# Causal rotary attention and eight-expert feed-forward stages over 4096 tokens

A Trainium2 kernel in raw Bass for eight cores, and a series of changes to it. Each change is traced through the code, then its result is given.

The attention stage walks eight chunks of 512 queries and eight head pairs per chunk, with `pair_steps(c)` key blocks for each pair. Tensor writes scores into `s_ps`, scalar turns them into `P` with `Exp`, and `weigh` accumulates values and row sums in `o_ps`; vector copies the result out and multiplies it by the sums' reciprocals, which travel through DRAM on the sync queue. Between these steps the engines draw pieces from the same `stream(c)`, which carries projections, rotary turns, output projections, the second normalisation and gate scores, at the pace that `fill_due` sets. Explicit semaphores order the engines: `_pv` counts weighed steps, `_axD` and `_axE` hand PSUM banks over, and parity pairs such as `_xr0` and `_xr1` count the DMAs of double-buffered tiles. A feed-forward stage then routes tokens to eight experts behind a fence of final counts.

## The inputs

The reference program's inputs, by name, type and shape, before any split over the cores:

~~~text
L0_attn_x: float32 [8, 4096, 1024]
L0_attn_wq: float32 [1024, 1024]
L0_attn_bq: float32 [1024]
L0_attn_wk: float32 [1024, 1024]
L0_attn_bk: float32 [1024]
L0_attn_wv: float32 [1024, 1024]
L0_attn_bv: float32 [1024]
L0_attn_wo: float32 [1024, 1024]
L0_attn_bo: float32 [1024]
L0_ffn_gate_w: float32 [8, 1024]
L0_ffn_w1: float32 [8, 1024, 4096]
L0_ffn_w2: float32 [8, 4096, 1024]
~~~

## The kernel

This version passes the check below. Parts that the changes do not touch are left out, as marked.

~~~python
import numpy as np
from contextlib import ExitStack
from itertools import chain, count
import concourse.bass as bass
import concourse.mybir as mybir
from concourse.bass import IndirectOffsetOnAxis
from concourse.bass_utils import run_bass_kernel_spmd
F32 = mybir.dt.float32
BF16 = mybir.dt.bfloat16
U32 = mybir.dt.uint32
I32 = mybir.dt.int32
ALU = mybir.AluOpType
AF = mybir.ActivationFunctionType
AX = mybir.AxisListType.X
S_LEN, D, H, DH, E, FF = 4096, 1024, 16, 64, 8, 4096
NT = S_LEN // 128
NCORES = 8
CAP = 1024
SEARCH = 15
def host_consts():
    c = {}
    c["ident"] = np.eye(128, dtype=np.float32)
# ... lines 23 to 46 left out
CONST_SPECS = {
# ... lines 48 to 53 left out
FFN_COUNTS = {
# ... lines 55 to 62 left out
    "_w2A": 1024, "_w2B": 1024,
}
ATTN_SEMS = (
    "_wq", "_wk", "_wv", "_wo", "_bl", "_xl0", "_xl1", "_xl2", "_cs0", "_cs1", "_xn", "_axD",
    "_axE0", "_axE1", "_axE2", "_axE3", "_axE4", "_axE5", "_rt", "_vone", "_rp", "_vr", "_xt0", "_xt1", "_qt0", "_qt1", "_kt0", "_kt1", "_ks0", "_ks1", "_vs0", "_vs1", "_kl0", "_kl1", "_vl0", "_vl1",
    "_qk", "_ex", "_pv", "_mk", "_oE", "_rS0", "_rS1", "_rc", "_rd0", "_rd1", "_bc", "_nm",
    "_xr0", "_xr1", "_x2v", "_xs0", "_xs1", "_n2", "_ns0", "_ns1", "_nt0", "_nt1", "_gs",
)
NP = 4
def pair_steps(c):
    return 4 * (c + 1)
def first_step(gp):
    c, p = gp // 8, gp % 8
    return 16 * c * (c + 1) + p * pair_steps(c)
def stream(c):
# ... lines 78 to 101 left out
                yield "stats", t, 0
                yield "out", t + 1, 0
                yield "root", t, 0
                if j == 3:
                    yield "gate", t - 1, 0
                yield "out", t + 1, 1
    else:
        for t in range(4 * co, 4 * co + 4):
            yield "out", t, 0
            if t > 4 * co:
                yield "root", t - 1, 0
                yield "apply", t - 1, 0
            elif c == 8:
                yield "root", t - 1, 0
                yield "apply", t - 1, 0
            yield "out", t, 1
            yield "stats", t, 0
            if t > 4 * co or c == 8:
                yield "gate", t - 1, 0
    if c == 8:
        yield from (("root", 31, 0), ("apply", 31, 0), ("gate", 31, 0))
UNIT_PIECES = {"proj": 9, "out": 9, "gate": 1, "pause": 1}
UNITS = [event for c in range(-1, 9) for event in stream(c) if event[0] in ("proj", "out", "gate")]
UNIT_BANK = [u % 6 if u < 24 else u % 2 for u in range(len(UNITS))]
UNIT_TURN = [UNIT_BANK[:u].count(b) for u, b in enumerate(UNIT_BANK)]
def copies_on_scalar(c):
    return c <= 1
def sums_on_gpsimd(c):
    return c <= 0
PIECES = [sum(UNIT_PIECES.get(kind, 0) for kind, _i, _part in stream(c)) for c in range(8)]
AHEAD = [40, 40, 40, 40, 40, 40, 0, 0]
AHEAD_FIRST = 24
def fill_due(c, t):
    steps = 8 * pair_steps(c)
    first = sum(PIECES[:c]) + (AHEAD[c - 1] if c >= 1 else AHEAD_FIRST)
    last = sum(PIECES[:c + 1]) + AHEAD[c]
    begin = 3 * steps // 8 if c == 7 else 0
    length = steps - begin - (10 if c >= 6 else 0)
    early = 5 if c == 7 else 0
    if t < begin:
        return first + min(early, (t + 1) * early // (steps // 4))
    return first + max(early, min(last - first, early + (t + 1 - begin) * (last - first - early) // length))
def units_through(i):
    return UNITS.index(("proj", i, 5)) + 1
# ... lines 146 to 152 left out
def keys_ready(c):
    return next(t for t in range(8 * pair_steps(c)) if fill_due(c, t) >= sum(PIECES[:c]) + keys_stored(c))
def build_program():
    nc = bass.Bass("TRN2", target_bir_lowering=False)
    x_in = nc.dram_tensor("x", [S_LEN, D], F32, kind="ExternalInput").ap()
    wqkvo = {m: nc.dram_tensor(m, [128, 8 * D], F32, kind="ExternalInput").ap()
             for m in ("wq", "wk", "wv", "wo")}
    bqkvo = {m: nc.dram_tensor(m, [1, D], F32, kind="ExternalInput").ap()
             for m in ("bq", "bk", "bv", "bo")}
    gate_wT = nc.dram_tensor("gate_wT", [D, E], F32, kind="ExternalInput").ap()
    w1 = nc.dram_tensor("w1", [E * 16, 128, 2048], F32, kind="ExternalInput").ap()
    w2 = nc.dram_tensor("w2", [E * 16, 128, 2048], F32, kind="ExternalInput").ap()
    cdram = {k: nc.dram_tensor("c_" + k, sh, dt, kind="ExternalInput").ap()
             for k, (sh, dt, _) in CONST_SPECS.items()}
    cdram["cos_t"] = nc.dram_tensor("c_cos_t", [S_LEN, 32], F32, kind="ExternalInput").ap()
    cdram["sin_t"] = nc.dram_tensor("c_sin_t", [S_LEN, 32], F32, kind="ExternalInput").ap()
    cdram["tokval"] = nc.dram_tensor("c_tokval", [128, NT * E * 2], F32, kind="ExternalInput").ap()
    out = nc.dram_tensor("out", [S_LEN, D], F32, kind="ExternalOutput").ap()
    x_res = nc.dram_tensor("x_res", [S_LEN, D], F32, kind="Internal").ap()
    xn_sp = nc.dram_tensor("xn_sp", [S_LEN, D], BF16, kind="Internal").ap()
    wbf = nc.dram_tensor("wbf", [4, 128, 8 * D], BF16, kind="Internal").ap()
    kT_d = nc.dram_tensor("kT_d", [8, 128, S_LEN], BF16, kind="Internal").ap()
    v_d = nc.dram_tensor("v_d", [8, 128, NT, 130], BF16, kind="Internal").ap()
    rl_d = nc.dram_tensor("rl_d", [2, 2, 512], F32, kind="Internal").ap()
    es = ExitStack()
    block = es.enter_context(nc.Block())
    def semaphores(stage, names):
        return {n: es.enter_context(nc.semaphore(stage + n)) for n in names}
    G = semaphores("", ("c_ld", "c_ldg", "wbf"))
    csb = {}
    for k, (sh, dt, sbdt) in CONST_SPECS.items():
        csb[k] = es.enter_context(nc.sbuf_tensor("s_" + k, sh, sbdt))
    csb["gateT"] = es.enter_context(nc.sbuf_tensor("s_gateT", [128, 64], BF16))
    def _(sync):
        for k, (sh, dt, sbdt) in CONST_SPECS.items():
            if sbdt == dt:
                sync.dma_start(out=csb[k][:], in_=cdram[k]).then_inc(G["c_ld"], 16)
    block.sync(_)
    def _(gp):
        for k, (sh, dt, sbdt) in CONST_SPECS.items():
            if sbdt != dt:
                gp.dma_start(out=csb[k][:], in_=cdram[k]).then_inc(G["c_ldg"], 16)
        gp.dma_start(out=csb["gateT"][:].rearrange("p (c e) -> p c e", c=8),
                     in_=gate_wT.rearrange("(c p) e -> p c e", p=128)).then_inc(G["c_ldg"], 16)
    block.gpsimd(_)
    C_LDG = 16 * sum(sbdt != dt for _s, dt, sbdt in CONST_SPECS.values())
    C_LD = 16 * len(CONST_SPECS) - C_LDG
    C_LDG += 16
    scores = es.enter_context(nc.sbuf_tensor("s_scores", [128, 256], F32))
    def emit_ffn(t, run, S, src, target, copy_in, fence, scored):
        ffn = ExitStack()
        sb = lambda name, sh, dt: ffn.enter_context(nc.sbuf_tensor(t + name, sh, dt))
        ps = lambda name, sh, dt: ffn.enter_context(nc.psum_tensor(t + name, sh, dt))
        at = {name: run * per_run for name, per_run in FFN_COUNTS.items()}
        def wait_stage(eng):
            for sem, value in fence:
                eng.wait_ge(sem, value)
        xin_st = sb("_xin", [128, 8 * D], BF16)
        xinT = sb("_xinT", [128, 8 * 1024], BF16)
# ... lines 212 to 227 left out
        sbe = lambda name, sh, dt: early.enter_context(nc.sbuf_tensor(t + name, sh, dt))
# ... lines 229 to 271 left out
        def _(sync):
            wait_stage(sync)
            for i in range(0 if scored else NT):
                if i >= 4:
                    sync.wait_ge(S["_xn"], at["_xn"] + i - 3)
                sync.dma_start(out=xb[i % 4][:], in_=src[i * 128:(i + 1) * 128, :]).then_inc(S[f"_ldx{i % 4}"], 16)
                if i >= 4:
                    k = i - 4
                    sync.dma_start(out=xn_sp[k * 128:(k + 1) * 128, :], in_=xnb[k % 3][:]).then_inc(S[f"_xst{k % 3}"], 16)
            for k in range(NT if scored else NT - 4, NT):
                sync.wait_ge(S["_xn"], at["_xn"] + k + 1)
                sync.dma_start(out=xn_sp[k * 128:(k + 1) * 128, :], in_=xnb[k % 3][:]).then_inc(S[f"_xst{k % 3}"], 16)
            if copy_in:
                for k in range(8):
                    if k >= 4:
                        sync.wait_ge(S["_hp"], at["_hp"] + 6 * (k - 3))
                    sync.dma_start(out=target[k * 512:(k + 1) * 512, :], in_=src[k * 512:(k + 1) * 512, :]).then_inc(S["_ini"], 16)
            for e in range(1, E):
                sync.wait_ge(S["_gat"], at["_gat"] + 128 * (e + 1))
                sync.wait_ge(S["_hp"], at["_hp"] + 32 * e)
                for j in range(8):
                    sync.dma_start_transpose(out=xinT[:].rearrange("p (c t) -> p c t", c=8)[:, :, j * 128:(j + 1) * 128],
                                             in_=xin_st[:, j * D:(j + 1) * D]).then_inc(S["_xt"], 16)
        block.sync(_)
        def _(s):
            wait_stage(s)
            s.wait_ge(G["c_ld"], C_LD)
            for i in range(0 if scored else NT + 1):
                if i < NT:
                    s.wait_ge(S["_var"], at["_var"] + i + 1)
                    s.activation(out=sd[i % 2][:], in_=mv[i % 2][:, 1:2], func=AF.Sqrt, bias=csb["eps"][:]).then_inc(S["_sd"], 1)
                if i >= 1:
                    k = i - 1
                    s.wait_ge(S["_trD"], at["_trD"] + k + 1)
                    if k >= 2:
                        s.wait_ge(S["_gts"], at["_gts"] + k - 1)
                    s.copy(out=xnT[k % 2][:], in_=ln_tr[k % 2]).then_inc(S["_trE"], 1)
            s.wait_ge(S["_sx"], at["_sx"] + 1)
            s.activation(out=prob[:], in_=prob[:], func=AF.Exp).then_inc(S["_ex"], 1)
        block.scalar(_)
        def _(v):
# ... lines 313 to 318 left out
            for i in range(0 if scored else NT + 1):
                if i < NT:
# ... lines 321 to 324 left out
                    if i >= 2:
                        v.wait_ge(S["_sd"], at["_sd"] + i - 1)
                    v.bn_aggr(out=mv[i % 2][:], in_=bst[i % 2][:])
                    v.drain().then_inc(S["_var"], 1)
                if i >= 1:
                    k = i - 1
                    v.wait_ge(S["_sd"], at["_sd"] + k + 1)
                    v.reciprocal(out=rs[k % 2][:], in_=sd[k % 2][:])
                    if k >= 3:
# ... lines 334 to 433 left out
        def _(gp):
            wait_stage(gp)
            gp.dma_start(out=tvs[:], in_=cdram["tokval"]).then_inc(S["_tv"], 16)
# ... lines 437 to 471 left out
        def _(gp):
            def load_w1(n):
                gp.dma_start(out=w1sb[n % 6][:], in_=w1[n]).then_inc(S[f"_w1l{n % 6}"], 16)
            def load_w2(half, e, k):
                gp.dma_start(out=w2sb[half][:, k * 2048:(k + 1) * 2048], in_=w2[16 * e + 8 * half + k]).then_inc(S["_w2A" if half == 0 else "_w2B"], 16)
            def gather(e):
                gp.wait_ge(S["_ls"], at["_ls"] + e + 1)
# ... lines 479 to 531 left out
        def _(tn):
# ... lines 533 to 549 left out
            for e in range(E):
# ... lines 551 to 567 left out
                for half in range(2):
                    tn.wait_ge(S["_w2A" if half == 0 else "_w2B"], at["_w2A"] + 128 * (e + 1))
                    for j in range(8):
                        n = 16 * e + 8 * half + j
# ... lines 572 to 580 left out
        def _(s):
            def untangle(j):
                s.wait_ge(S["_xiD"], at["_xiD"] + j + 1)
                s.copy(out=xinT[:].rearrange("p (c t) -> p c t", c=8)[:, :, j * 128:(j + 1) * 128],
                       in_=xi_tr[j % 2].rearrange("p (c t) -> p c t", c=8)).then_inc(S["_xiE"], 1)
            for j in range(8):
                untangle(j)
            for e in range(E):
                for fc in range(32):
                    s.wait_ge(S["_hp"], at["_hp"] + 32 * e + fc + 1)
                    s.activation(out=hsb[:, fc * 1024:(fc + 1) * 1024], in_=h_ps[fc % 2].ap()[:], func=AF.Gelu).then_inc(S["_gel"], 1)
        block.scalar(_)
        def _(v):
# ... lines 594 to 626 left out
            for e in range(E):
                if e + 1 < E:
                    make_list(e + 1)
                for half in range(2):
                    for j in range(8):
# ... lines 632 to 635 left out
                        v.tensor_scalar(out=ysb[n % 4][:], in0=y_ps[j % 2].ap()[:], scalar1=gts[e % 2][:, j:j + 1], scalar2=None,
                                        op0=ALU.mult).then_inc(S["_yev"], 1)
        block.vector(_)
        ffn.close()
        return [(S[f"_sca{s4}"], at[f"_sca{s4}"] + 512) for s4 in range(4)]
    def emit_attn(t, fence, weights_free):
        att = ExitStack()
        sb = lambda name, sh, dt: att.enter_context(nc.sbuf_tensor(t + name, sh, dt))
        ps = lambda name, sh, dt: att.enter_context(nc.psum_tensor(t + name, sh, dt))
        S = semaphores(t, ATTN_SEMS)
        def wait_stage(eng):
            for sem, value in fence:
                eng.wait_ge(sem, value)
        w_sb = {m: sb("_" + m, [128, 8 * D], BF16) for m in ("wq", "wk", "wv", "wo")}
        brow = sb("_brow", [4, D], BF16)
        kbuf = [sb(f"_kb{i}", [128, S_LEN], BF16) for i in range(2)]
        vbuf = [sb(f"_vb{i}", [128, NT * 130], BF16) for i in range(2)]
        QT = [sb(f"_QT{i}", [128, 8 * 512], BF16) for i in range(2)]
        OT = [sb(f"_OT{i}", [128, 8 * 512], BF16) for i in range(2)]
# ... lines 655 to 666 left out
        P = [sb(f"_P{i}", [128, 1024], BF16) for i in range(NP)]
        oU = [sb(f"_oU{i}", [65, 512], F32) for i in range(4)]
        bc = sb("_bcr", [64, 1024], F32)
        R = [sb(f"_R{i}", [128, 8], F32) for i in range(2)]
# ... lines 671 to 673 left out
        bst = sb("_bst", [128, 12], F32)
        mv = sb("_mv", [128, 2], F32)
        nw = sb("_nw", [128, 5], F32)
        mv2 = sb("_mv2", [128, 2], F32)
        nw2 = sb("_nw2", [128, 5], F32)
        x2s = [x2t[i % 2] for i in range(28)] + [xb[0], xb[1], xb[2], x2t[0]]
        x1_loaded = [(f"_xr{i % 2}", 16 * (i // 2 + 1)) for i in range(28)] + [("_xl0", 192), ("_xl1", 192), ("_xl2", 176), ("_xr0", 240)]
        xn2s = [xn2] * 28 + [xnb[0], xnb[1], qkb[0][0], qkb[0][1]]
        xnT2s = [xnT2] * 28 + [xnT[0], xnT[1], kst[0], kst[1]]
        s_ps = [ps(f"_s{i}", [128, 1024], F32) for i in range(2)]
        o_ps = [ps(f"_o{i}", [128, 512], F32) for i in range(2)]
        ax_ps = [ps(f"_ax{i}", [128, 512], F32) for i in range(2)]
        banks = [ax_ps[0].ap(), ax_ps[1].ap()] + [s_ps[i // 2].ap()[:, i % 2 * 512:i % 2 * 512 + 512] for i in range(4)]
        def axf(u):
            return banks[UNIT_BANK[u]]
        def bank_free(u):
            return S[f"_axE{UNIT_BANK[u]}"]
        def load_kv(eng, gp):
            c, p, b = gp // 8, gp % 8, gp % 2
            if gp >= 2:
                eng.wait_ge(S["_pv"], first_step(gp - 1))
            if p == 0:
                for par in range(2):
                    eng.wait_ge(S[f"_ks{par}"], 32 * (c + 1))
                    eng.wait_ge(S[f"_vs{par}"], 32 * (c + 1))
            keys = 512 * (c + 1)
            eng.dma_start(out=kbuf[b][:, 0:keys], in_=kT_d[p][:, 0:keys]).then_inc(S[f"_kl{b}"], 16)
            eng.dma_start(out=vbuf[b][:, 0:4 * (c + 1) * 130], in_=v_d[p][:, 0:4 * (c + 1), :].rearrange("p t v -> p (t v)")).then_inc(S[f"_vl{b}"], 16)
        def _(sync):
            sync.wait_ge(*weights_free)
            sync.wait_ge(G["wbf"], 256)
            for r, m in enumerate(("wq", "wk", "wv", "wo")):
                sync.dma_start(out=w_sb[m][:], in_=wbf[r]).then_inc(S["_" + m], 16)
            wait_stage(sync)
            def load_x(i):
                if i < NT:
                    if i >= 3:
                        sync.wait_ge(S["_xn"], i - 2)
                    sync.dma_start(out=xb[i % 3][:], in_=x_res[i * 128:(i + 1) * 128, :]).then_inc(S[f"_xl{i % 3}"], 16)
            def load_angles(k):
                if k < 16:
                    if k >= 2:
                        sync.wait_ge(S["_rp"], 8 * (k - 1))
                    for tab, name in ((cosb, "cos_t"), (sinb, "sin_t")):
                        sync.dma_start(out=tab[k % 2][:].rearrange("p (i c) -> p i c", i=2),
                                       in_=cdram[name][k * 256:(k + 1) * 256, :].rearrange("(i p) c -> p i c", p=128)).then_inc(S[f"_cs{k % 2}"], 16)
            def store_v(i):
                sync.wait_ge(S["_vr"], 2 * (i + 1))
                sync.dma_start(out=v_d[:, :, i, :].rearrange("c p v -> p c v"),
                               in_=vst[i % 2][:].rearrange("p (c v) -> p c v", c=8)).then_inc(S[f"_vs{i % 2}"], 16)
            def turn_x(i):
                if i < NT:
# ... lines 726 to 729 left out
            def turn_q(i):
                ca, j = i // 4, i % 4
                sync.wait_ge(S["_rp"], 4 * i + 2)
                if ca >= 2:
                    sync.wait_ge(S["_qk"], first_step(8 * (ca - 1)))
                sync.dma_start_transpose(out=QT[ca % 2][:].rearrange("p (c s) -> p c s", c=8)[:, :, j * 128:(j + 1) * 128],
                                         in_=qkb[0][i % 2][:]).then_inc(S[f"_qt{i % 2}"], 16)
            def turn_k(i):
                sync.wait_ge(S["_rp"], 4 * i + 4)
                if i >= 2:
                    sync.wait_ge(S[f"_ks{i % 2}"], 16 * (i // 2))
                sync.dma_start_transpose(out=kst[i % 2][:].rearrange("p (c s) -> p c s", c=8), in_=qkb[1][i % 2][:]).then_inc(S[f"_kt{i % 2}"], 16)
            def store_k(i):
                sync.wait_ge(S[f"_kt{i % 2}"], 16 * (i // 2 + 1))
                sync.dma_start(out=kT_d[:, :, i * 128:(i + 1) * 128].rearrange("c p s -> p c s"),
                               in_=kst[i % 2][:].rearrange("p (c s) -> p c s", c=8)).then_inc(S[f"_ks{i % 2}"], 16)
            def load_x1(i):
                if i < 2:
                    sync.wait_ge(S["_rp"], 32)
                elif i in (28, 29, 30):
                    sync.wait_ge(S["_xn"], NT)
                else:
                    before = i - 2 if i < 28 else 26
                    sync.wait_ge(S["_n2"], before + 1)
                    sync.wait_ge(S[f"_xs{before % 2}"], 16 * (before // 2 + 1))
                sync.dma_start(out=x2s[i][:], in_=x_res[i * 128:(i + 1) * 128, :]).then_inc(S[x1_loaded[i][0]], 16)
            def store_x2(i):
                sync.wait_ge(S["_x2v"], 2 * (i + 1))
                sync.dma_start(out=out[i * 128:(i + 1) * 128, :], in_=x2s[i][:]).then_inc(S[f"_xs{i % 2}"], 16)
            def turn_x2(i):
                sync.wait_ge(S["_n2"], i + 1)
                if i < 28:
                    sync.wait_ge(S["_gs"], i)
                elif i < 30:
                    sync.wait_ge(S["_axD"], units_through(NT - 1))
                else:
                    sync.wait_ge(S[f"_ks{i % 2}"], 256)
                sync.dma_start_transpose(out=xnT2s[i][:].rearrange("p (c s) -> p c s", c=8), in_=xn2s[i][:]).then_inc(S[f"_nt{i % 2}"], 16)
                sync.dma_start(out=xn_sp[i * 128:(i + 1) * 128, :], in_=xn2s[i][:]).then_inc(S[f"_ns{i % 2}"], 16)
            def fill(c):
                if c == 7:
                    for i in (28, 29, 30):
                        load_x1(i)
                for kind, i, part in stream(c):
                    if kind == "proj":
                        if part == 0:
                            load_x(i + 3)
                            turn_x(i + 1)
                            if i % 4 >= 1:
                                store_v(i - 1)
                                store_k(i - 1)
                            if i % 2 == 1:
                                load_angles(i // 2 + 1)
                            if i in (8, 9):
                                load_x1(i - 8)
                        for p in range(9):
                            if (part, p) == (2, 4):
                                turn_q(i)
                            if (part, p) == (4, 6):
                                turn_k(i)
                            yield
                    elif kind == "out":
                        for p in range(9):
                            if i % 4 == 2 and (part, p) == (0, 5) and c < 7:
                                store_v(4 * c + 7)
                                store_k(4 * c + 7)
                            yield
                        if part == 1:
                            store_x2(i)
                    elif kind == "apply":
                        turn_x2(i)
                        if i + 2 < 28:
                            load_x1(i + 2)
                        elif i == 26:
                            load_x1(31)
                    elif kind in ("gate", "pause"):
                        yield
                if c < 1:
                    store_v(4 * c + 7)
                    store_k(4 * c + 7)
            def sums_out(gp):
                b = gp % 2
                for h in range(2):
                    sync.wait_ge(S["_oE"], 2 * gp + h + 1)
                    sync.dma_start(out=R[b][:, 4 * h:4 * h + 4], in_=oU[2 * b + h][64:65, :]).then_inc(S[f"_rS{b}"], 16)
            def shares_out(gp):
                sync.wait_ge(S["_rc"], gp + 1)
                sync.dma_start(out=rl_d[gp % 2].rearrange("h (p j) -> p h j", j=4),
                               in_=Rr[gp % 2][:].rearrange("p (h j) -> p h j", h=2)).then_inc(S[f"_rd{gp % 2}"], 16)
            def shares_back(gp):
                sync.wait_ge(S[f"_rd{gp % 2}"], 16 * (gp // 2 + 1))
                sync.dma_start(out=bc[:], in_=rl_d[gp % 2].rearrange("h q -> (h q)").unsqueeze(0).to_broadcast([64, 1024])).then_inc(S["_bc"], 16)
            load_x(0)
            load_x(1)
            load_x(2)
            load_angles(0)
            turn_x(0)
            for _x in fill(-1):
                pass
            load_kv(sync, 0)
            pieces, done = chain.from_iterable(fill(c) for c in range(8)), 0
            for c in range(8):
                for p in range(8):
                    gp = 8 * c + p
                    for k in range(pair_steps(c)):
                        if k == 0 and gp >= 2:
                            shares_back(gp - 2)
                        if k == 1 and p < 7 and c == 7:
                            load_kv(sync, gp + 1)
                        if k == 2 and gp >= 1:
                            sums_out(gp - 1)
                        due = fill_due(c, p * pair_steps(c) + k) + 1
                        for done in range(done + 1, due + 1):
                            next(pieces, None)
                        if p == 7 and c < 7 and k == max(2, keys_ready(c) - 7 * pair_steps(c)):
                            load_kv(sync, gp + 1)
                        if k == pair_steps(c) - 1 and gp >= 1:
                            shares_out(gp - 1)
            for _x in pieces:
                pass
            shares_back(62)
            sums_out(63)
            shares_out(63)
            shares_back(63)
            for _x in fill(8):
                pass
        block.sync(_)
        def _(gp_):
            wait_stage(gp_)
            for r, m in enumerate(("bq", "bk", "bv", "bo")):
                gp_.dma_start(out=brow[r:r + 1, :], in_=bqkvo[m]).then_inc(S["_bl"], 16)
            zero = gp_.to_reg(0.0)
            def fill(c):
                for kind, i, part in stream(c):
                    for _p in range(8):
                        yield
                    m, half = part // 2, part % 2
                    if m < 2:
                        r = 4 * i + part
                        gp_.wait_ge(S["_rt"], r + 1)
                        if i >= 2 and half == 0:
                            gp_.wait_ge(S[f"_{'qk'[m]}t{i % 2}"], 16 * (i // 2))
                        gp_.tensor_tensor(out=qkb[m][i % 2][:, half * 512:(half + 1) * 512], in0=t1[r % 2], in1=t2[r % 2],
                                          op=ALU.add).then_inc(S["_rp"], 1)
                    yield
            def mask(g, k):
# ... lines 876 to 894 left out
        def _(s):
            wait_stage(s)
            units = count()
            def fill(c):
                for kind, i, part in stream(c):
                    if kind in ("proj", "out"):
                        for _p in range(8):
                            yield
                        u = next(units)
                        if kind == "proj" and part >= 4:
                            s.wait_ge(S["_axD"], u + 1)
                            if i >= 2:
                                s.wait_ge(S[f"_vs{i % 2}"], 16 * (i // 2))
                            s.copy(out=vst[i % 2][:].rearrange("p (h f) -> p h f", f=65)[:, 8 * (part - 4):8 * (part - 4) + 8, 0:64],
                                   in_=axf(u).rearrange("p (h f) -> p h f", f=64)).then_inc(bank_free(u), 1)
                            s.drain().then_inc(S["_vr"], 1)
                        yield
                    elif kind == "gate":
                        next(units)
                        yield
            s.wait_ge(S["_vone"], 1)
            for _x in fill(-1):
                pass
            pieces, done = chain.from_iterable(fill(c) for c in range(8) if copies_on_scalar(c)), 0
            for c in range(8):
                for p in range(8):
                    gp = 8 * c + p
                    for k in range(pair_steps(c)):
                        g = first_step(gp) + k
                        q0 = 128 * k if k < 4 else 0
                        s.wait_ge(S["_qk"], g + 1)
                        if g >= NP:
                            s.wait_ge(S["_pv"], g - NP + 1)
                        s.activation(out=P[g % NP][:].rearrange("p (h q) -> p h q", h=2)[:, :, q0:512],
                                     in_=s_ps[g % 2].ap().rearrange("p (h q) -> p h q", h=2)[:, :, q0:512],
                                     func=AF.Exp, scale=0.125).then_inc(S["_ex"], 1)
                        if k == 2 and p < 7 and c < 7:
                            load_kv(s, gp + 1)
                        due = fill_due(c, p * pair_steps(c) + k)
                        for done in range(done + 1, due + 1):
                            next(pieces, None)
        block.scalar(_)
        def _(tn):
            wait_stage(tn)
            units = count()
            def project(i, m, half):
                u = next(units)
                if UNIT_TURN[u] > 0:
# ... lines 943 to 953 left out
                yield
            def out_project(co, j, half):
                u = next(units)
                tn.wait_ge(bank_free(u), UNIT_TURN[u])
                if co == 0:
                    tn.wait_ge(S["_wo"], 16)
                for p in range(8):
                    tn.wait_ge(S["_nm"], 8 * co + p + 1)
                    tn.matmul(axf(u), OT[co % 2][:, p * 512 + j * 128:p * 512 + (j + 1) * 128],
                              w_sb["wo"][:, p * D + half * 512:p * D + half * 512 + 512], start=(p == 0), stop=False)
                    yield
                tn.matmul(axf(u), csb["sel4"][:, 3 * 128:4 * 128], brow[:, half * 512:(half + 1) * 512],
                          start=False, stop=True).then_inc(S["_axD"], 1)
                yield
            def gate(i):
                u = next(units)
                tn.wait_ge(bank_free(u), UNIT_TURN[u])
                tn.wait_ge(S[f"_nt{i % 2}"], 16 * (i // 2 + 1))
                for dc in range(8):
                    inst = tn.matmul(axf(u)[:, 0:8], xnT2s[i][:, dc * 128:(dc + 1) * 128], csb["gateT"][:, dc * 8:(dc + 1) * 8],
                                     start=(dc == 0), stop=(dc == 7))
                inst.then_inc(S["_axD"], 1)
                yield
            def fill(c):
                for kind, i, part in stream(c):
                    if kind == "proj":
                        if part == 0:
                            tn.wait_ge(S[f"_xt{i % 2}"], 16 * (i // 2 + 1))
                        yield from project(i, ("wq", "wk", "wv")[part // 2], part % 2)
                    elif kind == "out":
                        yield from out_project(i // 4, i % 4, part)
                    elif kind == "gate":
                        yield from gate(i)
                    elif kind == "pause":
                        yield
            def score(gp, k):
                c, p = gp // 8, gp % 8
                g = first_step(gp) + k
                kb = 4 * c + k if k < 4 else k - 4
                q0 = 128 * k if k < 4 else 0
                if k == 0:
                    tn.wait_ge(S[f"_kl{gp % 2}"], 16 * (gp // 2 + 1))
                    if p == 0:
                        for par in range(2):
                            tn.wait_ge(S[f"_qt{par}"], 32 * (c + 1))
                if g >= 2:
                    tn.wait_ge(S["_ex"], g - 1)
                else:
                    for b in (2 * g + 2, 2 * g + 3):
                        tn.wait_ge(S[f"_axE{b}"], 4)
                for h in range(2):
                    inst = tn.matmul(s_ps[g % 2].ap()[:, h * 512 + q0:(h + 1) * 512],
                                     kbuf[gp % 2][64 * h:64 * h + 64, kb * 128:(kb + 1) * 128],
                                     QT[c % 2][64 * h:64 * h + 64, p * 512 + q0:(p + 1) * 512], start=True, stop=True)
                inst.then_inc(S["_qk"], 1)
            def weigh(gp, k):
                c = gp // 8
                g = first_step(gp) + k
                kb = 4 * c + k if k < 4 else k - 4
                q0 = 128 * k if k < 4 else 0
                if k == 0:
                    tn.wait_ge(S[f"_vl{gp % 2}"], 16 * (gp // 2 + 1))
                if k < 4:
                    tn.wait_ge(S["_mk"], 4 * gp + k + 1)
                else:
                    tn.wait_ge(S["_ex"], g + 1)
                for h in range(2):
                    if k == 0 and gp >= 1:
                        tn.wait_ge(S["_oE"], 2 * gp - 1 + h)
                    inst = tn.matmul(o_ps[h].ap()[0:65, q0:512], vbuf[gp % 2][:, kb * 130 + 65 * h:kb * 130 + 65 * h + 65],
                                     P[g % NP][:, h * 512 + q0:(h + 1) * 512], start=(k == 0), stop=(k == pair_steps(c) - 1))
                inst.then_inc(S["_pv"], 1)
            for _x in fill(-1):
                pass
            pieces, done = chain.from_iterable(fill(c) for c in range(8)), 0
            for done in range(1, AHEAD_FIRST + 1):
                next(pieces)
            for c in range(8):
                for p in range(8):
                    gp = 8 * c + p
                    for k in range(pair_steps(c)):
                        score(gp, k)
                        if k > 3:
                            weigh(gp, k - 2)
                        elif k == 3:
                            weigh(gp, 0)
                        elif k < 2 and gp >= 1:
                            weigh(gp - 1, pair_steps((gp - 1) // 8) - 2 + k)
                        due = fill_due(c, p * pair_steps(c) + k)
                        for done in range(done + 1, due + 1):
                            next(pieces, None)
                        if k == 3:
                            weigh(gp, 1)
            for _x in pieces:
                pass
            weigh(63, 30)
            weigh(63, 31)
            for _x in fill(8):
                pass
        block.tensor(_)
        def _(v):
            wait_stage(v)
            units = count()
            def ln_stats(i):
                if i < NT:
# ... lines 1059 to 1063 left out
                    v.drain()
            def root(mean_var, work):
                ve, half_ve, y, z, w = (work[:, k:k + 1] for k in range(5))
                v.tensor_scalar(out=ve, in0=mean_var[:, 1:2], scalar1=1e-5, scalar2=None, op0=ALU.add)
                v.drain()
                v.tensor_scalar(out=z.bitcast(I32), in0=ve.bitcast(I32), scalar1=1, scalar2=None, op0=ALU.logical_shift_right)
                v.tensor_scalar(out=half_ve, in0=ve, scalar1=-0.5, scalar2=None, op0=ALU.mult)
                v.drain()
                v.tensor_scalar(out=y.bitcast(I32), in0=z.bitcast(I32), scalar1=-1.0, scalar2=float(0x5f3759df), op0=ALU.mult, op1=ALU.add)
                for _r in range(3):
                    v.drain()
                    v.tensor_scalar(out=w, in0=y, scalar1=y, scalar2=half_ve, op0=ALU.mult, op1=ALU.mult)
                    v.drain()
                    v.tensor_scalar(out=y, in0=w, scalar1=1.5, scalar2=y, op0=ALU.add, op1=ALU.mult)
                v.drain()
            def ln_root(i):
                if i < NT:
                    root(mv, nw)
            def ln_apply(i):
                if i < NT:
                    if i >= 2:
                        v.wait_ge(S[f"_xt{i % 2}"], 16 * (i // 2))
                    v.tensor_scalar(out=xnb[i % 2][:], in0=xb[i % 3][:], scalar1=mv[:, 0:1], scalar2=nw[:, 2:3],
                                    op0=ALU.subtract, op1=ALU.mult).then_inc(S["_xn"], 1)
            def rotate(c, u, i, m, half):
                k, j = i // 2, i % 2
# ... lines 1090 to 1101 left out
                if sums_on_gpsimd(c) and r >= 2:
                    v.wait_ge(S["_rp"], r - 1)
                elif not sums_on_gpsimd(c) and r == 32:
                    v.wait_ge(S["_rp"], 32)
                v.wait_ge(S["_axD"], u + 1)
                v.tensor_tensor(out=t1[n].rearrange("p (h f) -> p h f", f=32), in0=axf(u).rearrange("p (h f) -> p h f", f=32),
                                in1=cos.to_broadcast([128, 16, 32]), op=ALU.mult)
                v.tensor_tensor(out=b[:, :, 0, :], in0=a[:, :, 1, :], in1=nsin[:].unsqueeze(1).to_broadcast([128, 8, 32]), op=ALU.mult)
                v.tensor_tensor(out=b[:, :, 1, :], in0=a[:, :, 0, :], in1=sin.to_broadcast([128, 8, 32]), op=ALU.mult).then_inc(bank_free(u), 1)
                v.drain().then_inc(S["_rt"], 1)
                if not sums_on_gpsimd(c):
                    if half == 0:
                        v.wait_ge(S[f"_{'qk'[m]}t{i % 2}"], 16 * (i // 2))
                    v.tensor_tensor(out=qkb[m][i % 2][:, half * 512:(half + 1) * 512], in0=t1[n], in1=t2[n],
                                    op=ALU.add).then_inc(S["_rp"], 1)
            def add_residual(i, half):
                u = next(units)
                v.wait_ge(S["_axD"], u + 1)
                if half == 0:
                    v.wait_ge(S[x1_loaded[i][0]], x1_loaded[i][1])
                x2 = x2s[i][:, half * 512:(half + 1) * 512]
                v.tensor_tensor(out=x2, in0=x2, in1=axf(u), op=ALU.add).then_inc(bank_free(u), 1)
                v.drain().then_inc(S["_x2v"], 1)
            def ln2_stats(i):
                v.bn_stats(out=bst[:, 0:6], in_=x2s[i][:, 0:512])
                v.bn_stats(out=bst[:, 6:12], in_=x2s[i][:, 512:1024])
                v.drain()
                v.bn_aggr(out=mv2[:], in_=bst[:])
                v.drain()
            def ln2_apply(i):
                if 1 <= i < 28:
                    v.wait_ge(S[f"_nt{(i - 1) % 2}"], 16 * ((i - 1) // 2 + 1))
                    v.wait_ge(S[f"_ns{(i - 1) % 2}"], 16 * ((i - 1) // 2 + 1))
                elif i >= 28:
                    v.wait_ge(S[f"_{'xq'[i // 30]}t{i % 2}"], 256)
                v.tensor_scalar(out=xn2s[i][:], in0=x2s[i][:], scalar1=mv2[:, 0:1], scalar2=nw2[:, 2:3],
                                op0=ALU.subtract, op1=ALU.mult).then_inc(S["_n2"], 1)
            def take_scores(i):
                u = next(units)
                v.wait_ge(S["_axD"], u + 1)
                v.tensor_copy(scores[:, i * 8:(i + 1) * 8], axf(u)[:, 0:8]).then_inc(bank_free(u), 1)
                v.drain().then_inc(S["_gs"], 1)
            def fill(c):
                for kind, i, part in stream(c):
                    if kind == "proj":
                        for _p in range(8):
                            yield
                        u = next(units)
                        if part < 4:
                            rotate(c, u, i, part // 2, part % 2)
                        elif not copies_on_scalar(c):
                            v.wait_ge(S["_axD"], u + 1)
                            v.wait_ge(S[f"_vs{i % 2}"], 16 * (i // 2))
                            v.tensor_copy(vst[i % 2][:].rearrange("p (h f) -> p h f", f=65)[:, 8 * (part - 4):8 * (part - 4) + 8, 0:64],
                                          axf(u).rearrange("p (h f) -> p h f", f=64)).then_inc(bank_free(u), 1)
                            v.drain().then_inc(S["_vr"], 1)
                        if part == 1:
                            ln_stats(i + 2)
                        elif part == 2:
                            ln_root(i + 2)
                        elif part == 4:
                            ln_apply(i + 2)
                        yield
                    elif kind == "out":
                        for _p in range(8):
                            yield
                        add_residual(i, part)
                        yield
                    elif kind == "stats":
                        ln2_stats(i)
                    elif kind == "root":
                        root(mv2, nw2)
                    elif kind == "apply":
                        ln2_apply(i)
                    elif kind == "gate":
                        take_scores(i)
                        yield
                    elif kind == "pause":
                        yield
            def take(gp):
                v.wait_ge(S["_pv"], first_step(gp) + pair_steps(gp // 8))
                for h in range(2):
                    v.tensor_copy(oU[2 * (gp % 2) + h][:], o_ps[h].ap()[0:65, :]).then_inc(S["_oE"], 1)
            def invert(gp):
                v.wait_ge(S[f"_rS{gp % 2}"], 32 * (gp // 2 + 1))
                v.reciprocal(out=Rr[gp % 2][:], in_=R[gp % 2][:]).then_inc(S["_rc"], 1)
            def share(gp):
                c, p = gp // 8, gp % 8
                v.wait_ge(S["_bc"], 16 * (gp + 1))
                v.drain()
                for h in range(2):
                    inst = v.tensor_tensor(out=OT[c % 2][64 * h:64 * h + 64, p * 512:(p + 1) * 512], in0=oU[2 * (gp % 2) + h][0:64, :],
                                           in1=bc[:, h * 512:(h + 1) * 512], op=ALU.mult)
                inst.then_inc(S["_nm"], 1)
# ... lines 1196 to 1219 left out
                            if gp >= 1:
                                invert(gp - 1)
            for _x in pieces:
                pass
            take(63)
            share(62)
            v.drain()
            invert(63)
            share(63)
            for _x in fill(8):
                pass
        block.vector(_)
        att.close()
        return [(S["_xs0"], 256), (S["_xs1"], 256), (S["_ns0"], 256), (S["_ns1"], 256), (S["_gs"], NT)]
    ffn_sems = semaphores("f", FFN_COUNTS)
# ... lines 1235 to 1237 left out
    def _(sync):
        for sem, value in done3:
            sync.wait_ge(sem, value)
# ... lines 1241 to 1276 left out
~~~

## The check

Each version is built for the chip and then run in the instruction-level simulator with its race detector on. The run must end, and the outputs must be finite and agree with the reference within bounds. A version can fail by a data race (a PSUM bank conflict among them), a semaphore race, a deadlock, NaN or inf, wrong values, a read of memory that it has not written, or a refusal by the build. The simulator fills memory that was never written with NaN and refuses most reads of bytes that still belong to an earlier tile.

## Change 1, to the kernel above

~~~diff
--- before.py
+++ after.py
@@ -807,6 +807,17 @@
                 if c < 1:
                     store_v(4 * c + 7)
                     store_k(4 * c + 7)
+            def load_kv(gp):
+                c, p, b = gp // 8, gp % 8, gp % 2
+                if gp >= 2:
+                    sync.wait_ge(S["_pv"], first_step(gp - 1))
+                if p == 0:
+                    for par in range(2):
+                        sync.wait_ge(S[f"_ks{par}"], 32 * (c + 1))
+                        sync.wait_ge(S[f"_vs{par}"], 32 * (c + 1))
+                keys = 512 * (c + 1)
+                sync.dma_start(out=kbuf[b][:, 0:keys], in_=kT_d[p][:, 0:keys]).then_inc(S[f"_kl{b}"], 16)
+                sync.dma_start(out=vbuf[b][:, 0:4 * (c + 1) * 130], in_=v_d[p][:, 0:4 * (c + 1), :].rearrange("p t v -> p (t v)")).then_inc(S[f"_vl{b}"], 16)
             def sums_out(gp):
                 b = gp % 2
                 for h in range(2):
@@ -826,7 +837,7 @@
             turn_x(0)
             for _x in fill(-1):
                 pass
-            load_kv(sync, 0)
+            load_kv(0)
             pieces, done = chain.from_iterable(fill(c) for c in range(8)), 0
             for c in range(8):
                 for p in range(8):
@@ -834,15 +845,15 @@
                     for k in range(pair_steps(c)):
                         if k == 0 and gp >= 2:
                             shares_back(gp - 2)
-                        if k == 1 and p < 7 and c == 7:
-                            load_kv(sync, gp + 1)
+                        if k == 1 and p < 7:
+                            load_kv(gp + 1)
                         if k == 2 and gp >= 1:
                             sums_out(gp - 1)
                         due = fill_due(c, p * pair_steps(c) + k) + 1
                         for done in range(done + 1, due + 1):
                             next(pieces, None)
                         if p == 7 and c < 7 and k == max(2, keys_ready(c) - 7 * pair_steps(c)):
-                            load_kv(sync, gp + 1)
+                            load_kv(gp + 1)
                         if k == pair_steps(c) - 1 and gp >= 1:
                             shares_out(gp - 1)
             for _x in pieces:
@@ -928,8 +939,6 @@
                         s.activation(out=P[g % NP][:].rearrange("p (h q) -> p h q", h=2)[:, :, q0:512],
                                      in_=s_ps[g % 2].ap().rearrange("p (h q) -> p h q", h=2)[:, :, q0:512],
                                      func=AF.Exp, scale=0.125).then_inc(S["_ex"], 1)
-                        if k == 2 and p < 7 and c < 7:
-                            load_kv(s, gp + 1)
                         due = fill_due(c, p * pair_steps(c) + k)
                         for done in range(done + 1, due + 1):
                             next(pieces, None)
@@ -1033,17 +1042,15 @@
                     gp = 8 * c + p
                     for k in range(pair_steps(c)):
                         score(gp, k)
-                        if k > 3:
+                        if k > 2:
                             weigh(gp, k - 2)
-                        elif k == 3:
-                            weigh(gp, 0)
                         elif k < 2 and gp >= 1:
                             weigh(gp - 1, pair_steps((gp - 1) // 8) - 2 + k)
                         due = fill_due(c, p * pair_steps(c) + k)
                         for done in range(done + 1, due + 1):
                             next(pieces, None)
-                        if k == 3:
-                            weigh(gp, 1)
+                        if k == 2:
+                            weigh(gp, 0)
             for _x in pieces:
                 pass
             weigh(63, 30)
~~~

The change issues every `load_kv` from the sync queue, at `k == 1` within a chunk, and moves `weigh(gp, 0)` to the end of step 2 and `weigh(gp, 1)` ahead of step 3's fill. Two things are to be checked: whether sync's `_pv` wait in `load_kv(gp + 1)` holds back nothing the tensor engine needs to satisfy it, and whether `weigh(gp, 0)`'s `_oE` wait depends on no later tensor work.

Tensor raises `_pv` once per `weigh`, so `first_step(gp)`, which `load_kv(gp + 1)` awaits, counts all weighs of pairs up to gp - 1. The last two are issued at steps 0 and 1 of pair gp, ahead of step 1's fill. By then tensor has drawn the `fill_due` pieces of step 0, and sync has drawn one more before `k == 1`; pair gp's keys went out during pair gp - 1. What sync holds back is fill that tensor draws behind those two weighs and, from `sums_out(gp - 1)` on, a chain that starts from `take(gp - 1)`, which waits for the same `_pv` count. So the wait withholds nothing that tensor needs, and the count also frees `kbuf[b]` and `vbuf[b]`.

`weigh(gp, 0)` waits for `_oE` at 2gp - 1 and 2gp, the two copies of `take(gp - 1)`. Their `_pv` count was issued at step 1. Between the old and the new place lies only `score(gp, 3)`, and `take` waits for `_pv` alone. `weigh(gp, 1)` follows at step 3, and `k - 2` and the two calls after the pair's last step cover the rest, so each step is weighed once, step 0 first.

Verdict: it passes the check.

Result: the version passed the check.

## Change 2, to the kernel above

~~~diff
--- before.py
+++ after.py
@@ -1033,10 +1033,8 @@
                     gp = 8 * c + p
                     for k in range(pair_steps(c)):
                         score(gp, k)
-                        if k > 3:
+                        if k > 2:
                             weigh(gp, k - 2)
-                        elif k == 3:
-                            weigh(gp, 0)
                         elif k < 2 and gp >= 1:
                             weigh(gp - 1, pair_steps((gp - 1) // 8) - 2 + k)
                         due = fill_due(c, p * pair_steps(c) + k)
~~~

The change lowers the threshold for `weigh(gp, k - 2)` in the tensor loop from `k > 3` to `k > 2` and removes the `elif k == 3` branch. Two things are to be checked: whether each step of a pair is weighed exactly once, beginning with the `start=True` matmul into `o_ps`, and whether each `_pv` count still means that the matching `P` buffer has been read.

At k = 3 the widened branch calls `weigh(gp, 1)`, since 3 - 2 = 1. The line `if k == 3:` below the fill still calls `weigh(gp, 1)`, and the only call of `weigh(gp, 0)` is gone. Step 1 is weighed twice and step 0 never, so no matmul into `o_ps` has `start=True`. Each pair still adds 4(c + 1) to `_pv`, but the count of 1 that releases the `Exp` of step 4 now stands for `P[1]`, not `P[0]`.

In `weigh`, the wait on `S[f"_vl{gp % 2}"]` stands under `if k == 0`, so tensor now never waits for a value load. The first value matmul is `weigh(0, 1)`: it waits for `_mk` and reads `vbuf[0]`, which sync's DMA fills and only `_vl0` reports. `_kl0`, awaited by the score, belongs to the key DMA, and the Trainium skill's page "DMA: Bandwidth & Descriptors" says completion is not FIFO per issuing engine. The read races the load. The missing start and `_oE` waits spoil `o_ps` too, but that matmul reads its operand before it writes a result.

Verdict: it fails with a data race.

Result: the version failed with a data race.

~~~text
RaceCondition: Single-core race (core 0)
READ(c_vb0) without proper synchronization with prior op WRITE(c_vb0) that updates c_vl0 to 16, but this READ only waited on c_vl0 >= 0. The prior op is SDMA packets on HWDGE queue of SP (qSPDynamicHW) engines 0,1,2,3,4,5,6,7,8,9,10,11,12,13,14,15 (#170 on engine 0).
Prior Instruction I-12910 :  SP DMACopy out=[dt.bfloat16@c_vb0_set:[[4160, 128], [1, 520]]] in=[dt.bfloat16@v_d_set:[[4160, 128], [1, 520]]] queue=qSPDynamicHW mode=Copy oob_is_err=True cce_op=AluOpType.bypass single_packet=False ant_dge_precooked=True  update:S[c_vl0]+=16
[cut]
~~~

## Change 3, on top of change 1

This one passes the check and is taken as given; a later change starts from it.

~~~diff
--- before.py
+++ after.py
@@ -688,17 +688,6 @@
             return banks[UNIT_BANK[u]]
         def bank_free(u):
             return S[f"_axE{UNIT_BANK[u]}"]
-        def load_kv(eng, gp):
-            c, p, b = gp // 8, gp % 8, gp % 2
-            if gp >= 2:
-                eng.wait_ge(S["_pv"], first_step(gp - 1))
-            if p == 0:
-                for par in range(2):
-                    eng.wait_ge(S[f"_ks{par}"], 32 * (c + 1))
-                    eng.wait_ge(S[f"_vs{par}"], 32 * (c + 1))
-            keys = 512 * (c + 1)
-            eng.dma_start(out=kbuf[b][:, 0:keys], in_=kT_d[p][:, 0:keys]).then_inc(S[f"_kl{b}"], 16)
-            eng.dma_start(out=vbuf[b][:, 0:4 * (c + 1) * 130], in_=v_d[p][:, 0:4 * (c + 1), :].rearrange("p t v -> p (t v)")).then_inc(S[f"_vl{b}"], 16)
         def _(sync):
             sync.wait_ge(*weights_free)
             sync.wait_ge(G["wbf"], 256)
~~~

## Change 4, on top of change 3

~~~diff
--- before.py
+++ after.py
@@ -677,7 +677,6 @@
         mv2 = sb("_mv2", [128, 2], F32)
         nw2 = sb("_nw2", [128, 5], F32)
         x2s = [x2t[i % 2] for i in range(28)] + [xb[0], xb[1], xb[2], x2t[0]]
-        x1_loaded = [(f"_xr{i % 2}", 16 * (i // 2 + 1)) for i in range(28)] + [("_xl0", 192), ("_xl1", 192), ("_xl2", 176), ("_xr0", 240)]
         xn2s = [xn2] * 28 + [xnb[0], xnb[1], qkb[0][0], qkb[0][1]]
         xnT2s = [xnT2] * 28 + [xnT[0], xnT[1], kst[0], kst[1]]
         s_ps = [ps(f"_s{i}", [128, 1024], F32) for i in range(2)]
@@ -741,7 +740,7 @@
                     before = i - 2 if i < 28 else 26
                     sync.wait_ge(S["_n2"], before + 1)
                     sync.wait_ge(S[f"_xs{before % 2}"], 16 * (before // 2 + 1))
-                sync.dma_start(out=x2s[i][:], in_=x_res[i * 128:(i + 1) * 128, :]).then_inc(S[x1_loaded[i][0]], 16)
+                sync.dma_start(out=x2s[i][:], in_=x_res[i * 128:(i + 1) * 128, :]).then_inc(S[f"_xr{i % 2}"], 16)
             def store_x2(i):
                 sync.wait_ge(S["_x2v"], 2 * (i + 1))
                 sync.dma_start(out=out[i * 128:(i + 1) * 128, :], in_=x2s[i][:]).then_inc(S[f"_xs{i % 2}"], 16)
@@ -1114,7 +1113,7 @@
                 u = next(units)
                 v.wait_ge(S["_axD"], u + 1)
                 if half == 0:
-                    v.wait_ge(S[x1_loaded[i][0]], x1_loaded[i][1])
+                    v.wait_ge(S[f"_xr{i % 2}"], 16 * (i // 2 + 1))
                 x2 = x2s[i][:, half * 512:(half + 1) * 512]
                 v.tensor_tensor(out=x2, in0=x2, in1=axf(u), op=ALU.add).then_inc(bank_free(u), 1)
                 v.drain().then_inc(S["_x2v"], 1)
~~~

The change drops `x1_loaded`, so the loads of tiles 28 to 31 also signal `_xr0` or `_xr1` by parity, and `add_residual` waits for `16 * (i // 2 + 1)`. Two things are to be checked: whether `load_x1` issues each parity's tiles in the order those counts assume, and whether each awaited count is reachable only once tile `i` has fully landed in `x2s[i]`.

`apply` of tile i issues `load_x1(i + 2)` while i + 2 < 28, so tiles up to 27 go out in order within a parity. `fill(7)`, however, opens with `for i in (28, 29, 30):` before it walks `stream(7)`, and that stream yields `apply` 24 only after `out` 25 part 0. Tile 26 is therefore loaded behind 28 and 30. On `_xr0`, tiles 0 to 22 are twelve loads and make 192; tile 28 makes 208, tile 30 makes 224, tile 24 makes 240, and tile 26 is the sixteenth, 256.

`add_residual(26, 0)` waits for 16 * (26 // 2 + 1) = 224. That count is complete once tile 30 is in `xb[2]`, and its other wait, `_axD`, comes from tensor. Nothing orders the vector add on `x2t[0]` behind tile 26's DMA into `x2t[0]`, so the read races the write.

Tile 24's 208 also shares the semaphore with tile 28. Tile 27 has the same fault on `_xr1`, where tile 29 goes ahead of it, but its add comes later.

Verdict: it fails with a data race.

Result: the version failed with a data race.

~~~text
RaceCondition: Single-core race (core 0)
READ(c_x2t0) without proper synchronization with prior op WRITE(c_x2t0) that updates c_xr0 to 256, but this READ only waited on c_xr0 >= 240. The prior op is SDMA packets on HWDGE queue of SP (qSPDynamicHW) engines 0,1,2,3,4,5,6,7,8,9,10,11,12,13,14,15 (#825 on engine 0).
Prior Instruction I-14277 :  SP DMACopy out=[dt.float32@c_x2t0_set:[[1024, 128], [1, 1024]]] in=[dt.float32@x_res_set+3407872:[[1024, 128], [1, 1024]]] queue=qSPDynamicHW mode=Copy oob_is_err=True cce_op=AluOpType.bypass single_packet=False ant_dge_precooked=True  update:S[c_xr0]+=16
Current Instruction I-32730 : DVE TensorTensor out=[dt.float32@c_x2t0_set:[[1024, 128], [1, 512]]] in=[dt.float32@c_x2t0_set:[[1024, 128], [1, 512]], dt.float32@c_ax1_set:[[512, 128], [1, 512]]] op=AluOpType.add  update:S[c_axE1]++1
~~~

## Change 5, to the kernel above

~~~diff
--- before.py
+++ after.py
@@ -66,7 +66,7 @@
     "_wq", "_wk", "_wv", "_wo", "_bl", "_xl0", "_xl1", "_xl2", "_cs0", "_cs1", "_xn", "_axD",
     "_axE0", "_axE1", "_axE2", "_axE3", "_axE4", "_axE5", "_rt", "_vone", "_rp", "_vr", "_xt0", "_xt1", "_qt0", "_qt1", "_kt0", "_kt1", "_ks0", "_ks1", "_vs0", "_vs1", "_kl0", "_kl1", "_vl0", "_vl1",
     "_qk", "_ex", "_pv", "_mk", "_oE", "_rS0", "_rS1", "_rc", "_rd0", "_rd1", "_bc", "_nm",
-    "_xr0", "_xr1", "_x2v", "_xs0", "_xs1", "_n2", "_ns0", "_ns1", "_nt0", "_nt1", "_gs",
+    "_xr0", "_xr1", "_x2v", "_xs0", "_xs1", "_n2", "_ns0", "_ns1", "_nt0", "_nt1", "_gs", "_st", "_sd", "_rb",
 )
 NP = 4
 def pair_steps(c):
@@ -105,21 +105,28 @@
                 if j == 3:
                     yield "gate", t - 1, 0
                 yield "out", t + 1, 1
-    else:
-        for t in range(4 * co, 4 * co + 4):
+    elif c == 7:
+        for t in range(24, 28):
             yield "out", t, 0
-            if t > 4 * co:
-                yield "root", t - 1, 0
-                yield "apply", t - 1, 0
-            elif c == 8:
+            if t > 24:
                 yield "root", t - 1, 0
                 yield "apply", t - 1, 0
             yield "out", t, 1
             yield "stats", t, 0
-            if t > 4 * co or c == 8:
+            if t > 24:
                 yield "gate", t - 1, 0
-    if c == 8:
-        yield from (("root", 31, 0), ("apply", 31, 0), ("gate", 31, 0))
+    else:
+        for t in range(28, 32):
+            yield "out", t, 0
+            if t > 28:
+                yield "norm", t - 1, 0
+            yield "out", t, 1
+            yield "stats", t, 0
+            if t == 28:
+                yield "gate", 27, 0
+        yield "norm", 31, 0
+        for t in range(28, 32):
+            yield "gate", t, 0
 UNIT_PIECES = {"proj": 9, "out": 9, "gate": 1, "pause": 1}
 UNITS = [event for c in range(-1, 9) for event in stream(c) if event[0] in ("proj", "out", "gate")]
 UNIT_BANK = [u % 6 if u < 24 else u % 2 for u in range(len(UNITS))]
@@ -678,6 +685,7 @@
         nw2 = sb("_nw2", [128, 5], F32)
         x2s = [x2t[i % 2] for i in range(28)] + [xb[0], xb[1], xb[2], x2t[0]]
         x1_loaded = [(f"_xr{i % 2}", 16 * (i // 2 + 1)) for i in range(28)] + [("_xl0", 192), ("_xl1", 192), ("_xl2", 176), ("_xr0", 240)]
+        late = t1[0]
         xn2s = [xn2] * 28 + [xnb[0], xnb[1], qkb[0][0], qkb[0][1]]
         xnT2s = [xnT2] * 28 + [xnT[0], xnT[1], kst[0], kst[1]]
         s_ps = [ps(f"_s{i}", [128, 1024], F32) for i in range(2)]
@@ -796,7 +804,7 @@
                             yield
                         if part == 1:
                             store_x2(i)
-                    elif kind == "apply":
+                    elif kind in ("apply", "norm"):
                         turn_x2(i)
                         if i + 2 < 28:
                             load_x1(i + 2)
@@ -851,6 +859,7 @@
             sums_out(63)
             shares_out(63)
             shares_back(63)
+            turn_x2(27)
             for _x in fill(8):
                 pass
         block.sync(_)
@@ -933,6 +942,19 @@
                         due = fill_due(c, p * pair_steps(c) + k)
                         for done in range(done + 1, due + 1):
                             next(pieces, None)
+            s.wait_ge(S["_rp"], 4 * NT)
+            s.activation(out=late[:, 20:21], in_=csb["eps"][:], func=AF.Sqrt)
+            for k in range(5):
+                if k < 4:
+                    s.wait_ge(S["_st"], k + 1)
+                    s.activation(out=late[:, 8 + k:9 + k], in_=late[:, 2 * k + 1:2 * k + 2], func=AF.Sqrt, bias=csb["eps"][:]).then_inc(S["_sd"], 1)
+                if k >= 1:
+                    i = 27 + k
+                    s.wait_ge(S["_rb"], k)
+                    s.wait_ge(S[f"_{'xq'[i // 30]}t{i % 2}"], 256)
+                    s.activation(out=xn2s[i][:], in_=x2s[i][:], func=AF.Identity, scale=late[:, 11 + k:12 + k],
+                                 bias=late[:, 15 + k:16 + k]).then_inc(S["_n2"], 1)
+            s.activation(out=late[:, 21:22], in_=csb["eps"][:], func=AF.Exp)
         block.scalar(_)
         def _(tn):
             wait_stage(tn)
@@ -1123,19 +1145,29 @@
                 v.tensor_tensor(out=x2, in0=x2, in1=axf(u), op=ALU.add).then_inc(bank_free(u), 1)
                 v.drain().then_inc(S["_x2v"], 1)
             def ln2_stats(i):
+                into = mv2[:] if i < 28 else late[:, 2 * (i - 28):2 * (i - 28) + 2]
                 v.bn_stats(out=bst[:, 0:6], in_=x2s[i][:, 0:512])
                 v.bn_stats(out=bst[:, 6:12], in_=x2s[i][:, 512:1024])
                 v.drain()
-                v.bn_aggr(out=mv2[:], in_=bst[:])
-                v.drain()
+                v.bn_aggr(out=into, in_=bst[:])
+                if i < 28:
+                    v.drain()
+                else:
+                    v.drain().then_inc(S["_st"], 1)
             def ln2_apply(i):
-                if 1 <= i < 28:
+                if i >= 1:
                     v.wait_ge(S[f"_nt{(i - 1) % 2}"], 16 * ((i - 1) // 2 + 1))
                     v.wait_ge(S[f"_ns{(i - 1) % 2}"], 16 * ((i - 1) // 2 + 1))
-                elif i >= 28:
-                    v.wait_ge(S[f"_{'xq'[i // 30]}t{i % 2}"], 256)
                 v.tensor_scalar(out=xn2s[i][:], in0=x2s[i][:], scalar1=mv2[:, 0:1], scalar2=nw2[:, 2:3],
                                 op0=ALU.subtract, op1=ALU.mult).then_inc(S["_n2"], 1)
+            def ln2_scale(i):
+                k = i - 28
+                v.wait_ge(S["_sd"], k + 1)
+                v.reciprocal(out=late[:, 12 + k:13 + k], in_=late[:, 8 + k:9 + k])
+                v.drain()
+                v.tensor_scalar(out=late[:, 16 + k:17 + k], in0=late[:, 2 * k:2 * k + 1], scalar1=-1.0, scalar2=late[:, 12 + k:13 + k],
+                                op0=ALU.mult, op1=ALU.mult)
+                v.drain().then_inc(S["_rb"], 1)
             def take_scores(i):
                 u = next(units)
                 v.wait_ge(S["_axD"], u + 1)
@@ -1173,6 +1205,8 @@
                         root(mv2, nw2)
                     elif kind == "apply":
                         ln2_apply(i)
+                    elif kind == "norm":
+                        ln2_scale(i)
                     elif kind == "gate":
                         take_scores(i)
                         yield
@@ -1223,8 +1257,9 @@
                 pass
             take(63)
             share(62)
-            v.drain()
+            root(mv2, nw2)
             invert(63)
+            ln2_apply(27)
             share(63)
             for _x in fill(8):
                 pass
~~~

The change normalises tiles 28 to 31 on the scalar engine through `late`, which reuses `t1[0]`, moves tile 27's normalisation before `share(63)`, and postpones the last four gates. Two things are to be checked: whether the `_st`, `_sd`, `_rb` and `_n2` waits form no cycle, and whether every scalar write to `late` is ordered against all other uses of those bytes, the next stage's included.

For tile 28 + k, vector signals `_st`, waits for `_sd` at k + 1 and signals `_rb`. Scalar awaits `_st` 1, `_st` 2, `_rb` 1, `_st` 3, `_rb` 2, `_st` 4, `_rb` 3, `_rb` 4, and each `_sd` precedes the `_rb` that depends on it, so there is no cycle. Scalar first writes `late` after `_rp` reaches 4 * NT = 128, when every sum has read `t1[0]`. Its columns 8 to 11, 20 and 21 are apart from vector's 0 to 7 and 12 to 19, and nothing in this stage reads column 21.

`turn_x2(28)` raises `_nt0` to 240 and `turn_x2(30)` to 256. `gate(28)` waits for 240, but `stream(8)` now yields it behind `norm` 31. `turn_x2(30)` waits for `_n2` at 31 and `_ks0`; that `_n2` rests on `_st` 4, `_rb` 3 and `_qt0`, and none needs `gate(28)`.

The second increment is thus unordered against the wait, and either transpose can meet it. By the Trainium skill's DMA page, early engine completions of the later DMA can fill the count before `xnT[0]` has landed. Tiles 29 and 31 repeat this on `_nt1`, later on sync's queue.

Verdict: it fails with a semaphore race.

Result: the version failed with a semaphore race.

~~~text
SemaphoreRace: SP (I-14214) increments semaphore 207:c_nt0 from 240 to 256 and is not ordered after PE (I-29123)'s wait for it >= 240, which can be met by SP (I-14202) (incremented it to 240) and also by this update: on hardware the wait may pass after either.
~~~
